# A change to a kernel

A Trainium2 kernel in raw Bass. Each change is traced through the code before it is run; then its result is given, and at the end why.

## The inputs

From the reference program:

~~~python
kernel_name = 'mk_metaformer_d2_conv_nchw256_r4_a5b920'
~~~

The reference program's inputs, by name, type and shape:

~~~text
x: float32 [16, 64, 56, 56]
L0_conv_w_l: float32 [1, 16, 3, 3, 3]
L0_conv_b_l: float32 [1]
L0_conv_w_r: float32 [1, 16, 3, 3, 3]
L0_conv_b_r: float32 [1]
L0_ffn_Wg: float32 [64, 8]
L0_ffn_bg: float32 [8]
L0_ffn_W1: float32 [8, 64, 256]
L0_ffn_b1: float32 [8, 256]
L0_ffn_W2: float32 [8, 256, 64]
L0_ffn_b2: float32 [8, 64]
L1_conv_weights: float32 [36864, 1]
L1_conv_real_scaling_factor: float32 [1, 64, 1, 1]
L1_ffn_Wr: float32 [64, 8]
L1_ffn_br: float32 [8]
L1_ffn_W1: float32 [8, 64, 128]
L1_ffn_b1: float32 [8, 128]
L1_ffn_W2: float32 [8, 128, 64]
L1_ffn_b2: float32 [8, 64]
L1_ffn_gamma: float32 [64]
L1_ffn_beta: float32 [64]
~~~

## The kernel

This version passes the check below. Parts that the changes do not touch are left out, as marked.

~~~python
from contextlib import ExitStack
import concourse.bass as bass
from concourse import mybir
F32 = mybir.dt.float32
F32R = mybir.dt.float32r
BF16 = mybir.dt.bfloat16
I32 = mybir.dt.int32
ALU = mybir.AluOpType
ACT = mybir.ActivationFunctionType
AX = mybir.AxisListType
P = 128
T, C, HH, WW = 16, 64, 56, 56
PIX = HH * WW
NP = T // 2
ROWS = 8
KT = HH // ROWS
NT = NP * KT
TW = ROWS * WW
SUB = 4
GW = TW // SUB
HALF = 16
E = 8
# ... lines 23 to 29 left out
ST = 32
DT = NT - ST
CHUNK = 8
NCH = ST // CHUNK
CG = CHUNK * SUB * 2
NPR = E * (E - 1) // 2
BT = 256
NB = -(-((ST * TW * 2 + NPR * (BT - 1)) // BT) // 4) * 4
ROWW = C + 2
SUBW = 2 * ROWW + 2 * E
# ... lines 40 to 42 left out
ROUND = 12582912.0
EPS_C, EPS_T = 1e-6, 1e-5
def build(nc, A, out):
    top = ExitStack()
    semaphores = []
    def sem(ctx, name):
        s = ctx.enter_context(nc.semaphore(name))
        semaphores.append(s)
        return s
    def sbuf(ctx, name, shape, dt=F32):
        return ctx.enter_context(nc.sbuf_tensor(name, shape, dt))
    def psum(ctx, name, shape, dt=F32):
        return ctx.enter_context(nc.psum_tensor(name, shape, dt))
# ... lines 56 to 59 left out
    Z = dram("scr_gated", [NT + 2 * KT, 4 * HALF, TW])
    XN2 = dram("scr_xn2", [DT, P, TW])
    WT = dram("scr_wtok", [DT, 2 * E, TW])
    ROWS_OF = dram("scr_rows", [ST, GW, SUB * SUBW])
    XS = dram("scr_sorted", [NB * BT, ROWW])
    YS = dram("scr_sorted_out", [NB * BT, C])
    PID = dram("scr_pair_of_block", [GW, 2], I32)
# ... lines 67 to 69 left out
    X = sbuf(top, "X", [P, NT, TW])
# ... lines 71 to 80 left out
    def wait(engine, s, value):
        if not isinstance(value, int) or value > 0:
            engine.wait_ge(s, value)
# ... lines 84 to 94 left out
        def __init__(self, ctx, tag, nx, nv, depth=2, group=0, xc=None, split=None):
# ... lines 96 to 178 left out
    with top:
        moe0 = ExitStack()
# ... lines 181 to 293 left out
                def _(dve):
                    dve.memset(EPS[:, 0:1], EPS_C).then_inc(eps_set, 1)
                    dve.memset(EPS[:, 1:2], EPS_T).then_inc(eps_set, 1)
                    def step(n, m):
                        ln.dve_newton(dve, n, m, EPS_C)
                        wait(dve, xn_stored[m % 4], 8 * (n - m % 4))
                        wait(dve, part_ready, n - 3)
                        wait(dve, added, n - 3)
                        ln.dve_scale(dve, n, m, xn[:, m % 4])
                    every_tile(dve, step, UNIT, 0)
                @block.gpsimd
                def _(pool):
                    pool.memset(zero[:], 0.0).then_inc(zero_set, 1)
                    def step(n, m):
                        pool.wait_ge(ln.normed, n + 1)
                        x = tile(X, n)
                        pool.tensor_tensor(x, x, xn[:, m % 4], ALU.add).then_inc(added, 1)
                    every_tile(pool, step, UNIT, 0)
        with ExitStack() as ctx:
# ... lines 313 to 319 left out
            with nc.Block() as block:
# ... lines 321 to 336 left out
                def _(pool):
                    pool.memset(gt[:], 0.0).then_inc(zeroed, 1)
                @block.vector
                def _(dve):
                    for h in range(2):
                        for r in (0, HH + 1):
                            dve.memset(pb[h][:, r, :], 0.0).then_inc(zeroed, 1)
                    dve.wait_ge(z_in, 16 * NP)
                    for k in range(KT):
                        for f in range(4):
                            dve.wait_ge(spread, 4 * k + f + 1)
                            dve.tensor_tensor(z[:, f, k], bps[:, f, 0:TW], z[:, f, k], ALU.mult).then_inc(gated, 1)
# ... lines 349 to 371 left out
                def _(act):
                    act.wait_ge(zeroed, 5)
                    act.wait_ge(loaded, 16 * (4 + NP))
                    for k in range(KT):
                        act.wait_ge(summed, k + 1)
                        if k >= 2:
                            act.wait_ge(spread, 4 * (k - 1))
                        act.activation(gt[0:2 * T, k % 2], gps[:, k % 2, 0:TW], ACT.Tanh, bias=gb[:]).then_inc(tanhed, 1)
        gates.close()
        LG = sbuf(moe0, "logits", [GW, DT * SUB * 2, E])
        pos = sbuf(moe0, "position", [GW, ST * SUB * 2], I32)
        pw = sbuf(moe0, "pair_weights", [GW, ST * SUB * 2, 2])
        hs = sbuf(moe0, "hidden", [P, 2 * CH0, 2, TW])
        onehot = hs[0:GW].rearrange("p k a w -> p (k a w)").bitcast(BF16)\
            .rearrange("p (c j g) -> p c j g", c=NCH, j=NPR)
        rank = sbuf(moe0, "rank", [GW, NCH, CG])
# ... lines 388 to 396 stand in the diff
            xn = sbuf(ctx, "xn2", [P, 4, TW])
            raw = sbuf(ctx, "rows", [GW, 2, SUB, SUBW])
            lgs = sbuf(ctx, "sparse_logits", [GW, 2, CG, E])
            down_from = sbuf(ctx, "down_from", [GW, CG, E])
            key = sbuf(ctx, "rank_key", [GW, CG, E])
            rest = sbuf(ctx, "rank_rest", [GW, CG, E])
            top = sbuf(ctx, "rank_top", [GW, 2, CG])
            who = sbuf(ctx, "rank_who", [GW, 2, CG])
            hi = sbuf(ctx, "rank_hi", [GW, CG])
# ... lines 406 to 421 stand in the diff
                    def load(n, b):
# ... lines 423 to 438 stand in the diff
                            load(n, n // 4 % 2)
                        if ST <= n - 5 < NT:
                            sp.wait_ge(ln.normed, n - 4)
                            sp.dma_start(XN2[n - 5 - ST], xn[:, (n - 5) % 4]).then_inc(xn_stored[(n - 5) % 4], 16)
                        if 0 <= n - 6 < ST:
                            sp.wait_ge(raw_done, 2 * (n - 6) + 2)
                            sp.dma_start(ROWS_OF[n - 6], raw[:, n % 2].rearrange("p s w -> p (s w)"))\
                                .then_inc(raw_stored[n % 2], 16)
                    for b in range(4):
# ... lines 448 to 467 stand in the diff
                            wait(pe, raw_done, 2 * n + h - 1)
                            for s in range(2):
                                cols = slice(GW * (2 * h + s), GW * (2 * h + s) + GW)
                                if n < ST:
                                    mm = pe.matmul(rows_half(h)[:, s], xn[:, n % 4, cols], rg[:], start=True, stop=True)
                                else:
# ... lines 474 to 485 stand in the diff
                def _(act):
                    def copy_rows(n):
                        wait(act, lg_done, n - 1)
                        wait(act, raw_stored[n % 2], 16 * (min(n, ST) // 2))
                        for h in range(2):
                            act.wait_ge(rows_ready, 2 * n + h + 1)
                            if n < ST:
                                act.activation(raw[:, n % 2, 2 * h:2 * h + 2], rows_half(h), ACT.Copy).then_inc(raw_done, 1)
                            else:
                                act.activation(raw[:, n % 2, 2 * h:2 * h + 2, 2 * ROWW:], rows_half(h)[:, :, 2 * ROWW:],
                                               ACT.Copy).then_inc(raw_done, 1)
                    for n in range(NT + 5):
                        if 0 <= n - 1 < NT:
                            ln.act_square(act, n - 1, n - 1)
                        if 0 <= n - 2 < NT:
# ... lines 501 to 515 stand in the diff
                            k = n % CHUNK * SUB * 2
                            to = lgs[:, n // CHUNK % 2, k:k + SUB * 2, :]
                        else:
                            to = LG[:, (n - ST) * SUB * 2:(n - ST + 1) * SUB * 2, :]
                        dve.tensor_tensor(to.rearrange("p (s i) e -> p s (i e)", i=2), raw[:, n % 2, :, 2 * ROWW:],
                                          bg[:].rearrange("p (s i) e -> p s (i e)", i=2), ALU.add).then_inc(lg_done, 1)
                    def norm(n):
                        ln.dve_newton(dve, n, n, EPS_T)
                        wait(dve, rows_ready, 2 * (n - 3))
# ... lines 525 to 527 left out
                    def rank_step(c, s):
                        L = lgs[:, c % 2]
# ... lines 530 to 555 left out
                        elif s == 13:
                            ins = dve.tensor_tensor(lo[:], who[:, 0], who[:, 1], ALU.min)
                        elif s == 14:
                            ins = dve.scalar_tensor_tensor(out=code[:], in0=hi[:], scalar=float(E), in1=lo[:],
                                                           op0=ALU.mult, op1=ALU.add)
                        elif s == 15:
                            ins = dve.tensor_tensor(onehot[:, c], code[:].unsqueeze(1).broadcast_to(table),
                                                    code_of[:].unsqueeze(2).broadcast_to(table), ALU.is_equal)
                        elif s == 16:
                            o = onehot[:, c].rearrange("p j g -> p (j g)")
                            ins = dve.tensor_tensor_scan(seen[:].rearrange("p j g -> p (j g)"), o, o, 0.0, ALU.add, ALU.max)
                        elif s == 17:
                            ins = dve.tensor_copy(ends[:, c], seen[:, :, CG - 1])
                        elif s == 18:
                            ins = dve.tensor_tensor(seen[:], seen[:], onehot[:, c], ALU.mult)
# ... lines 571 to 581 stand in the diff
                            keep_logits(n - 6)
                        c, k = divmod(n - CHUNK - 6, CHUNK)
                        if 0 <= c < NCH:
# ... lines 585 to 590 stand in the diff
        w2 = sbuf(moe0, "w2", [P, E, CH0, C])
        b1 = sbuf(moe0, "b1", [P, E, CH0])
        b2 = sbuf(moe0, "b2", [P, E])
        S = sbuf(moe0, "tokens", [P, 2, TW])
        WB = sbuf(moe0, "w_bc", [P, 2, E, TW])
        countdown = sbuf(moe0, "countdown", [GW, G, E])
# ... lines 597 to 604 left out
        ident = sbuf(moe0, "ident", [P, P])
        wst = sbuf(moe0, "w_stage", [GW, 2, SUB, 32])
        wtt = sbuf(moe0, "w_strips", [P, 2, GW])
        wps = psum(moe0, "w_psum", [P, 2, 512])
        consts, prepared, top2_done, tanh_done, transposed, copied = (
            sem(moe0, "p4_" + s) for s in ("consts", "prepared", "top2", "tanh", "transposed", "copied"))
        tok_in = [sem(moe0, f"p4_tok{b}") for b in range(2)]
        wb_in = [sem(moe0, f"p4_wb{b}") for b in range(2)]
        wt_stored = [sem(moe0, f"p4_wt_stored{b}") for b in range(2)]
        SN = E * CH0
        NU = DT // 2
        TOP2_STEPS = 17
        GAP_STEP = 11
# ... lines 618 to 620 left out
        def load_tokens(sp, n, b):
            sp.dma_start(S[:, b], XN2[bass.ds(n, 1)].rearrange("o p w -> (o p) w")).then_inc(tok_in[b], 16)
        def load_weights(sp, n, b):
            for a in range(2):
                sp.dma_start(WB[C * a:C * a + C, b], WT[bass.ds(n, 1), E * a:E * a + E]
                             .rearrange("o e w -> (o e) w").partition_broadcast(C)).then_inc(wb_in[b], 16)
        def store_weights(sp, u):
            for b in range(2):
                sp.wait_ge(copied, 2 * u + b + 1)
                for s in range(SUB):
                    sp.dma_start(WT[bass.ds(2 * u + b, 1), :, GW * s:GW * (s + 1)]
                                 .rearrange("o r w -> (o r) w"), wtt[32 * s:32 * s + 2 * E, b])\
                        .then_inc(wt_stored[b], 16)
        def transpose_weights(pe, u):
            pe.wait_ge(top2_done, TOP2_STEPS * (u + 1))
            wait(pe, copied, 2 * u)
            for b in range(2):
                pe.transpose(weights_psum(b), wst[:, b].rearrange("p s r -> p (s r)"), ident[0:GW, 0:GW])\
                    .then_inc(transposed, 1)
        def tanh(act, u):
            act.wait_ge(top2_done, TOP2_STEPS * u + GAP_STEP + 1)
            act.activation(th[:], gap[:], ACT.Tanh, scale=0.5).then_inc(tanh_done, 1)
        def copy_weights(act, u):
            for b in range(2):
                act.wait_ge(transposed, 2 * u + 2)
                wait(act, wt_stored[b], 16 * SUB * u)
                act.activation(wtt[:, b], weights_psum(b), ACT.Copy).then_inc(copied, 1)
# ... lines 648 to 651 left out
        def top2_step(dve, u, s):
            L = LG[:, bass.ds(u * G, G), :]
# ... lines 654 to 668 left out
            elif s == 5:
                ins = dve.scalar_tensor_tensor(out=rest[:], in0=chosen[:, 0], scalar=-3.0e38, in1=L,
                                               op0=ALU.mult, op1=ALU.add)
            elif s == GAP_STEP:
                ins = dve.tensor_tensor(gap[:], best[:, 0], best[:, 1], ALU.subtract)
            elif s in (12, 13):
                if s == 12:
                    dve.wait_ge(tanh_done, u + 1)
                ins = dve.tensor_scalar(w12[:, s - 12], th[:], 0.5 if s == 12 else -0.5, 0.5, ALU.mult, ALU.add)
            elif s in (14, 15):
                ins = dve.tensor_tensor(chosen[:, s - 14], chosen[:, s - 14],
                                        w12[:, s - 14].unsqueeze(2).broadcast_to(over), ALU.mult)
            else:
                wait(dve, transposed, 2 * u)
# ... lines 683 to 795 stand in the diff
            xs = sbuf(ctx, "block_tokens", [P, 2, BT])
            ys = sbuf(ctx, "block_out", [P, 2, BT])
            share = sbuf(ctx, "block_shares", [P, 4, 2, 2])
# ... lines 799 to 814 stand in the diff
            got = [sem(ctx, f"p4s_got{b}") for b in range(4)]
            D1 = NU // 2
            ONE = SUB * SUBW
# ... lines 818 to 843 left out
            def turned_at(u, k, late):
                g, r = divmod(16 * (u - D1) + k - 3 - late, 3)
                return g if r == 0 and 0 <= g < ST - 1 else None
# ... lines 847 to 874 stand in the diff
                                       yo[:, n % 2].rearrange("p s c -> p (s c)")).then_inc(y_out[n % 2], 16)
                    for b in range(2):
                        pool.wait_ge(y_out[b], 16 * NB // 2)
                    for k in range(ST):
                        wait(pool, turned, k - 3)
                        for g in range(SUB * 2):
                            i = SUB * 2 * k + g
                            pool.indirect_dma_start(gathered(k)[:, C * g:C * g + C], None, YS,
                                                    bass.IndirectOffsetOnAxis(pos[:, i:i + 1], 0)).then_inc(got[k % 4], 16)
                @block.sync
                def _(sp):
# ... lines 886 to 900 left out
                    def step(n, m):
# ... lines 902 to 905 left out
                            sp.wait_ge(turn, n + 2)
                            load_rows(n + 5, (m + 1) % 4)
# ... lines 908 to 914 stand in the diff
                            refill(u, b)
                    store_weights(sp, D1)
                    refill(D1 - 1, 0)
                    sp.wait_ge(pid_in, 16)
                    sp.wait_ge(sent, 16 * ST * SUB * 2)
# ... lines 920 to 933 left out
                def _(pe):
# ... lines 935 to 1008 left out
                    def step(n, m):
# ... lines 1010 to 1016 left out
                        for c in range(CH0):
                            if in_blocks(n):
# ... lines 1019 to 1025 stand in the diff
                    pe.wait_ge(weighted, E * 2 * D1)
                    tokens_wait(0, 0)
                    turn_tokens(0, 0)
# ... lines 1029 to 1039 left out
                def _(act):
# ... lines 1041 to 1062 left out
                    def step(n, m):
                        if in_blocks(n - 1):
                            block_out(n - 1, (m - 1) % 4)
# ... lines 1066 to 1071 stand in the diff
                    every_block(act, step)
                    for u in range(D1, NU):
                        body(u, u + 2 < NU, u + 1 < NU)
                @block.vector
                def _(dve):
                    def add_back(g):
                        dve.wait_ge(turned, g + 1)
# ... lines 1079 to 1106 left out
                    def weigh_rows(n, m):
                        dve.wait_ge(back, n + 1)
                        wait(dve, y_out[m % 2], 8 * (n - m % 2))
                        for s in range(2):
                            dve.tensor_scalar(part[:, m % 2, s], back_psum(s)[:, C:2 * C],
                                              share[:, m % 4, s, 1:2], None, ALU.mult).then_inc(part_done, 1)
                        for s in range(2):
                            dve.wait_ge(part_done, 2 * n + s + 1)
                            dve.scalar_tensor_tensor(out=yo[:, m % 2, s], in0=back_psum(s)[:, 0:C],
                                                     scalar=share[:, m % 4, s, 0:1], in1=part[:, m % 2, s],
                                                     op0=ALU.mult, op1=ALU.add).then_inc(yo_done, 1)
                    def step(n, m):
                        if in_blocks(n + 2):
# ... lines 1120 to 1125 stand in the diff
                    every_block(dve, step)
                    for u in range(D1, NU):
                        body(u, u + 2 < NU)
                    add_back(ST - 1)
        moe0.close()
        with ExitStack() as ctx:
# ... lines 1132 to 1139 left out
            cps = psum(ctx, "conv_psum", [P, 2, 512])
# ... lines 1141 to 1310 left out
                    def link(ins, mark=None):
                        steps[0] += 1
                        ins.then_inc(s_v, 1)
                        dve.wait_ge(s_v, steps[0])
                        marks[mark] = steps[0]
# ... lines 1316 to 1319 left out
                        link(dve.tensor_tensor(t3["shift"][:], src[:], bc(mx[:]), ALU.subtract), mark)
# ... lines 1321 to 1329 left out
                    link(dve.tensor_copy(t3["rank"][:], t3["iota"][:]))
# ... lines 1331 to 1362 left out
                def _(act):
                    for n, mark in enumerate(("exp1", "exp2")):
                        act.wait_ge(s_v, marks[mark])
                        act.activation(t3["ex"][:], t3["shift"][:], ACT.Exp).then_inc(s_a, 1)
                    act.wait_ge(s_v, marks["exp3"])
                    act.activation(ee[:], dd[:], ACT.Exp).then_inc(s_a, 1)
# ... lines 1369 to 1381 left out
                def _(pool):
                    pool.sem_clear(first_stages)
                @block.sync
                def _(sp):
                    sp.dma_start(wr[0:C, :], A["w_route"]).then_inc(consts, 16)
                    sp.dma_start(wr[C:P, :], A["w_route"]).then_inc(consts, 16)
                    sp.dma_start(br[:].rearrange("p a e -> p (a e)"), A["b_route"].partition_broadcast(NP))\
                        .then_inc(consts, 16)
                    sp.wait_ge(s_v, marks["out"])
                    sp.dma_start(IDX, pidi[:].rearrange("p a s -> p (a s)")).then_inc(s_out, 16)
                    sp.dma_start(WSEL, wsel[:].rearrange("p a s -> p (a s)")).then_inc(s_out, 16)
                    sp.wait_ge(s_out, 32)
# ... lines 1394 to 1455 left out
                    def load_tokens(p, b, k):
                        sp.dma_start(u[:, b, k], XN4[bass.ds(KT * p + k, 1)].rearrange("o p w -> (o p) w"))\
                            .then_inc(tok_in[b][k], 16)
# ... lines 1459 to 1571 left out
                def _(pool):
                    def second(p, k):
                        pool.wait_ge(q_done, KT * p + k + 1)
                        pool.tensor_tensor(sq[:, k], sq[:, k], r[:, k], ALU.mult).then_inc(q2_done, 1)
                    def pair(p, b, last):
                        for k in range(KT):
                            second(p, k)
                    every_pair(pool, pair)
# ... lines 1580 to 1639 left out
def kernel(**inputs):
# ... lines 1641 to 1645 left out
    def zeros(*shape):
        return np.zeros(shape, f)
# ... lines 1648 to 1650 left out
        for im in range(2):
# ... lines 1652 to 1671 left out
    for im in range(2):
        w_gate[im, :, im] = v["L0_ffn_Wg"]
        conv_w[im, :, :, im] = v["L1_conv_weights"].reshape(C, C, 9).transpose(1, 2, 0)
    rows_gate = zeros(P, SUBW)
    for im in range(2):
# ... lines 1677 to 1682 stand in the diff
    a["before"] = np.triu(np.ones((GW, GW), f), 1)
    first, second = v["L0_ffn_W1"], v["L0_ffn_W2"].reshape(E, CH0, P, C).transpose(0, 2, 1, 3)
    pair_w = zeros(NPR, P, PWC)
# ... lines 1686 to 1693 left out
    w1 = v["L0_ffn_W1"].transpose(1, 0, 2).reshape(C, E * H0)
# ... lines 1695 to 1707 left out
    block = np.kron(np.eye(2), np.ones((C, C))) / C
# ... lines 1709 to 1717 left out
~~~

## The check

Each version is built for the chip and then run in the instruction-level simulator with its race detector on. The run must end, and the outputs must be finite and agree with the reference within bounds. A version can fail by a data race, a semaphore race, a deadlock, NaN or inf, wrong values, a read of memory that it has not written, or a refusal by the build. The simulator fills memory that was never written with NaN and refuses most reads of bytes that still belong to an earlier tile.

## Change 1, to the kernel above

~~~diff
--- before.py
+++ after.py
@@ -388,9 +388,31 @@
         ends = sbuf(moe0, "scan_ends", [GW, NCH, NPR])
         gaps = sbuf(moe0, "pair_gap", [GW, NCH * CG])
         lower = sbuf(moe0, "first_is_lower", [GW, NCH * CG])
+        move = sbuf(moe0, "moved_rows", [GW, 2, 2, SUB * SUBW])
+        sent, fixed = sem(moe0, "p4s_sent"), sem(moe0, "p4s_fixed")
+        rows_in = [sem(moe0, f"p4s_rows{b}") for b in range(2)]
+        NJ = ST // 2
+        EARLY = 2
+        def fetch(pool, j):
+            wait(pool, sent, 16 * 2 * SUB * 2 * (j - 1))
+            pool.dma_start(move[:, j % 2], ROWS_OF[2 * j:2 * j + 2].rearrange("t p w -> p t w"))\
+                .then_inc(rows_in[j % 2], 16)
+        def send(pool, j):
+            pool.wait_ge(rows_in[j % 2], 16 * (j // 2 + 1))
+            rows_ = move[:, j % 2].rearrange("p t (s w) -> p (t s) w", w=SUBW)
+            for im in range(2):
+                at = ROWW * im + C
+                pool.tensor_copy(rows_[:, :, at:at + 2],
+                                 pw[:, 16 * j:16 * j + 16, :].rearrange("p (q i) v -> p q i v", i=2)[:, :, im])\
+                    .then_inc(fixed, 1)
+            pool.wait_ge(fixed, 2 * j + 2)
+            for g in range(16):
+                sub, im = divmod(g, 2)
+                pool.indirect_dma_start(XS, bass.IndirectOffsetOnAxis(pos[:, 16 * j + g:16 * j + g + 1], 0),
+                                        rows_[:, sub, ROWW * im:ROWW * im + ROWW], None).then_inc(sent, 16)
         with ExitStack() as ctx:
-            zs = sbuf(ctx, "shifted", [P, 2, 4, TW])
-            zo = sbuf(ctx, "own", [P, 2, 4, TW])
+            win = sbuf(ctx, "shifted_and_own", [P, 2, 4, TW])
+            sel = sbuf(ctx, "shift_sel", [P, P])
             rg = sbuf(ctx, "rows_gate", [P, SUBW])
             bg = sbuf(ctx, "b_gate", [GW, SUB * 2, E])
             code_of = sbuf(ctx, "pair_code", [GW, NPR])
@@ -406,16 +428,40 @@
             lo = sbuf(ctx, "rank_lo", [GW, CG])
             code = sbuf(ctx, "rank_code", [GW, CG])
             seen = sbuf(ctx, "rank_seen", [GW, NPR, CG])
+            lane = sbuf(ctx, "lane", [GW, 2])
+            before = sbuf(ctx, "before", [GW, GW])
+            ones = sbuf(ctx, "ones_gw", [GW, GW])
+            row = sbuf(ctx, "row_counts", [GW, NCH, NPR])
+            nb = sbuf(ctx, "pair_blocks", [GW, 3, NPR])
+            end_b = sbuf(ctx, "pair_end", [GW, NPR])
+            beg_b = sbuf(ctx, "pair_begin", [GW, NPR])
+            base = sbuf(ctx, "pair_base", [GW, NCH, NPR])
+            found = sbuf(ctx, "base_found", [GW, CG])
+            signed = sbuf(ctx, "half_tanh", [GW, NCH * CG])
+            thp = sbuf(ctx, "pair_tanh", [GW, NCH * CG])
+            past = sbuf(ctx, "pairs_past", [GW, NPR])
+            pidf = sbuf(ctx, "pair_of_block", [GW, 2])
+            pidi = sbuf(ctx, "pair_of_block_i", [GW, 2], I32)
             rps = psum(ctx, "rows_psum", [P, 2, 512])
-            ln = Norm(ctx, "ln2", 4, 2)
-            consts, zeroed, moved, added, rows_ready, raw_done, lg_done, rank_done = (
-                sem(ctx, "p3_" + s) for s in ("consts", "zeroed", "moved", "added", "rows_ready", "raw", "lg_done", "rank"))
+            dps = psum(ctx, "shift_psum", [P, 512])
+            ln = Norm(ctx, "ln2", 3, 2)
+            consts, prepared, shifted, added, rows_ready, raw_done, lg_done, rank_done = (
+                sem(ctx, "p3_" + s) for s in ("consts", "prepared", "shifted", "added", "rows_ready", "raw", "lg_done", "rank"))
+            place_done, counted, thp_done, pid_out = (sem(ctx, "p3_" + s) for s in ("place", "counted", "tanh", "pid"))
             z_in = [sem(ctx, f"p3_z{b}") for b in range(2)]
             xn_stored = [sem(ctx, f"p3_xn_stored{b}") for b in range(4)]
             raw_stored = [sem(ctx, f"p3_raw_stored{b}") for b in range(2)]
             RANK_STEPS = 20
+            RANKED = CHUNK * (NCH + 1) + 5
+            COUNT_STEPS, WEIGHT_STEPS, BASE_STEPS, PID_STEPS = 2, 3, 9, 5
+            BASED = COUNT_STEPS + WEIGHT_STEPS + BASE_STEPS
+            PLACED = BASED + 3 * NCH
+            PLACE_STEPS = PLACED + PID_STEPS
+            COUNT_AT = 2 * SUBW
             def rows_half(h):
                 return rps[0:GW, h, 0:2 * SUBW].rearrange("p (s w) -> p s w", w=SUBW)
+            before_of = rps[0:GW, 0, COUNT_AT:COUNT_AT + NCH * NPR].rearrange("p (c j) -> p c j", j=NPR)
+            total_of = rps[0:GW, 0, COUNT_AT + NCH * NPR:COUNT_AT + NCH * NPR + NPR]
             with nc.Block() as block:
                 @block.sync
                 def _(sp):
@@ -423,16 +469,18 @@
                         def gated(tile_of, a, c0, c1):
                             return Z[tile_of:tile_of + 4, 2 * HALF * a + c0:2 * HALF * a + c1].rearrange("k c w -> c k w")
                         left, right = (0, HALF), (HALF, 2 * HALF)
-                        for a in range(2):
-                            sp.dma_start(zo[C * a:C * a + 2 * HALF, b], gated(n + KT, a, 0, 2 * HALF)).then_inc(z_in[b], 16)
-                        sp.dma_start(zs[0:HALF, b], gated(n + KT, 1, *left)).then_inc(z_in[b], 16)
-                        sp.dma_start(zs[HALF:2 * HALF, b], gated(n, 1, *right)).then_inc(z_in[b], 16)
-                        sp.dma_start(zs[C:C + HALF, b], gated(n + 2 * KT, 0, *left)).then_inc(z_in[b], 16)
-                        sp.dma_start(zs[C + HALF:C + 2 * HALF, b], gated(n + KT, 0, *right)).then_inc(z_in[b], 16)
+                        sp.dma_start(win[C:P, b], Z[n + KT:n + KT + 4].rearrange("k c w -> c k w")).then_inc(z_in[b], 16)
+                        sp.dma_start(win[0:HALF, b], gated(n + KT, 1, *left)).then_inc(z_in[b], 16)
+                        sp.dma_start(win[HALF:2 * HALF, b], gated(n, 1, *right)).then_inc(z_in[b], 16)
+                        sp.dma_start(win[2 * HALF:3 * HALF, b], gated(n + 2 * KT, 0, *left)).then_inc(z_in[b], 16)
+                        sp.dma_start(win[3 * HALF:C, b], gated(n + KT, 0, *right)).then_inc(z_in[b], 16)
+                    sp.dma_start(sel[:], A["shift_sel"]).then_inc(consts, 16)
                     sp.dma_start(rg[:], A["rows_gate"]).then_inc(consts, 16)
                     sp.dma_start(bg[:].rearrange("p s e -> p (s e)"), A["b_gate"].partition_broadcast(GW))\
                         .then_inc(consts, 16)
                     sp.dma_start(code_of[:], A["pair_code"].partition_broadcast(GW)).then_inc(consts, 16)
+                    sp.dma_start(before[:], A["before"]).then_inc(consts, 16)
+                    sp.dma_start(lane[:], A["lane"]).then_inc(consts, 16)
                     for n in range(NT + 6):
                         if n % 4 == 0 and n < NT:
                             wait(sp, added, n - 4)
@@ -448,20 +496,37 @@
                         sp.wait_ge(xn_stored[b], 16 * DT // 4)
                     for b in range(2):
                         sp.wait_ge(raw_stored[b], 16 * ST // 2)
+                    sp.wait_ge(place_done, PLACE_STEPS)
+                    sp.dma_start(PID, pidi[:]).then_inc(pid_out, 16)
+                    sp.wait_ge(pid_out, 16)
                 @block.gpsimd
                 def _(pool):
-                    for b in range(2):
-                        for a in range(2):
-                            pool.memset(zs[C * a + 2 * HALF:C * (a + 1), b], 0.0).then_inc(zeroed, 1)
-                    pool.wait_ge(zeroed, 8 + E)
-                    for n in range(NT):
-                        if n % 4 == 0:
-                            pool.wait_ge(z_in[n // 4 % 2], 96 * (n // 8 + 1))
-                        d = zs[:, n // 4 % 2, n % 4]
-                        pool.tensor_tensor(d, d, zo[:, n // 4 % 2, n % 4], ALU.subtract).then_inc(moved, 1)
+                    def stored_rows(j):
+                        for b in range(2):
+                            pool.wait_ge(raw_stored[b], 16 * (j + 1))
+                    stored_rows(0)
+                    fetch(pool, 0)
+                    for j in range(EARLY):
+                        stored_rows(j + 1)
+                        fetch(pool, j + 1)
+                        pool.wait_ge(place_done, BASED + 3 * (2 * j // CHUNK) + 3)
+                        send(pool, j)
                 @block.tensor
                 def _(pe):
-                    pe.wait_ge(consts, 48)
+                    pe.wait_ge(consts, 96)
+                    def shift(n):
+                        if n % 4 == 0:
+                            pe.wait_ge(z_in[n // 4 % 2], 80 * (n // 8 + 1))
+                        pe.matmul(dps[:, 0:TW], sel[:], win[:, n // 4 % 2, n % 4], start=True, stop=True).then_inc(shifted, 1)
+                    def count_rows():
+                        pe.wait_ge(place_done, COUNT_STEPS)
+                        for c in range(NCH):
+                            mm = pe.matmul(before_of[:, c], before[:], row[:, c], start=True, stop=(c == 0))
+                            for d in range(c):
+                                mm = pe.matmul(before_of[:, c], ones[:], row[:, d], start=False, stop=(d == c - 1))
+                        for c in range(NCH):
+                            mm = pe.matmul(total_of, ones[:], row[:, c], start=(c == 0), stop=(c == NCH - 1))
+                        mm.then_inc(counted, 1)
                     def rows_of(n):
                         pe.wait_ge(ln.normed, n + 1)
                         for h in range(2):
@@ -474,12 +539,17 @@
                                     mm = pe.matmul(rows_half(h)[:, s, 2 * ROWW:], xn[:, n % 4, cols], rg[:, 2 * ROWW:],
                                                    start=True, stop=True)
                             mm.then_inc(rows_ready, 1)
+                    shift(0)
                     for n in range(NT + 4):
                         if 0 <= n - 2 < NT:
                             ln.pe_var(pe, n - 2, n - 2)
+                        if n == RANKED + 2:
+                            count_rows()
                         if n < NT:
                             pe.wait_ge(added, n + 1)
                             ln.pe_centre(pe, n, n, tile(X, n))
+                        if n + 1 < NT:
+                            shift(n + 1)
                         if 0 <= n - 4 < NT:
                             rows_of(n - 4)
                 @block.scalar
@@ -501,15 +571,16 @@
                             ln.act_seed(act, n - 2, n - 2, 1)
                         if 0 <= n - 5 < NT:
                             copy_rows(n - 5)
+                        if n == RANKED:
+                            act.wait_ge(rank_done, RANK_STEPS * NCH)
+                            act.activation(thp[:], gaps[:], ACT.Tanh, scale=0.5).then_inc(thp_done, 1)
                 @block.vector
                 def _(dve):
-                    for b in range(2):
-                        for a in range(2):
-                            dve.memset(zo[C * a + 2 * HALF:C * (a + 1), b], 0.0).then_inc(zeroed, 1)
                     for e in range(E):
-                        dve.memset(down_from[:, :, e], float(E - e)).then_inc(zeroed, 1)
-                    dve.wait_ge(zeroed, 8 + E)
-                    dve.wait_ge(consts, 48)
+                        dve.memset(down_from[:, :, e], float(E - e)).then_inc(prepared, 1)
+                    dve.memset(ones[:], 1.0).then_inc(prepared, 1)
+                    dve.wait_ge(prepared, E + 1)
+                    dve.wait_ge(consts, 96)
                     def keep_logits(n):
                         dve.wait_ge(raw_done, 2 * n + 2)
                         if n < ST:
@@ -571,11 +642,73 @@
                         else:
                             ins = dve.tensor_reduce(rank[:, c], seen[:].rearrange("p j g -> p g j"), AX.X, ALU.add)
                         ins.then_inc(rank_done, 1)
+                    def place_step(s):
+                        if s == 0:
+                            dve.wait_ge(rank_done, RANK_STEPS * NCH)
+                        wait(dve, place_done, s)
+                        b = s - COUNT_STEPS - WEIGHT_STEPS
+                        c, t = divmod(s - BASED, 3)
+                        k, v = divmod(s - PLACED, 2)
+                        if s == 0:
+                            ins = dve.tensor_copy(row[:, :, 0], ends[:, :, 0])
+                        elif s == 1:
+                            ins = dve.tensor_tensor(row[:, :, 1:], ends[:, :, 1:], ends[:, :, :NPR - 1], ALU.subtract)
+                        elif s == 2:
+                            dve.wait_ge(thp_done, 1)
+                            ins = dve.scalar_tensor_tensor(out=signed[:], in0=lower[:], scalar=-0.5, in1=thp[:],
+                                                           op0=ALU.add, op1=ALU.mult)
+                        elif s == 3:
+                            ins = dve.tensor_scalar(pw[:, :, 0], signed[:], 0.5, None, ALU.add)
+                        elif s == 4:
+                            ins = dve.tensor_scalar(pw[:, :, 1], signed[:], -1.0, 0.5, ALU.mult, ALU.add)
+                        elif b == 0:
+                            dve.wait_ge(counted, 1)
+                            ins = dve.tensor_scalar(nb[:, 0], total_of, 1.0 / BT, 0.5 - 0.5 / BT, ALU.mult, ALU.add)
+                        elif b == 1:
+                            ins = dve.tensor_scalar(nb[:, 1], nb[:, 0], ROUND, None, ALU.add)
+                        elif b == 2:
+                            ins = dve.tensor_scalar(nb[:, 2], nb[:, 1], -ROUND, None, ALU.add)
+                        elif b == 3:
+                            ins = dve.tensor_tensor_scan(end_b[:], nb[:, 2], nb[:, 2], 0.0, ALU.add, ALU.max)
+                        elif b == 4:
+                            ins = dve.tensor_tensor(beg_b[:], end_b[:], nb[:, 2], ALU.subtract)
+                        elif b == 5:
+                            ins = dve.tensor_scalar(beg_b[:], beg_b[:], float(BT), -1.0, ALU.mult, ALU.add)
+                        elif b == 6:
+                            ins = dve.tensor_copy(base[:, :, 0], before_of[:, :, 0])
+                        elif b == 7:
+                            ins = dve.tensor_tensor(base[:, :, 1:], before_of[:, :, 1:], ends[:, :, :NPR - 1], ALU.subtract)
+                        elif b == 8:
+                            ins = dve.tensor_tensor(base[:], base[:], beg_b[:].unsqueeze(1).broadcast_to([GW, NCH, NPR]),
+                                                    ALU.add)
+                        elif s < PLACED and t == 0:
+                            ins = dve.tensor_tensor(seen[:], onehot[:, c],
+                                                    base[:, c].unsqueeze(2).broadcast_to([GW, NPR, CG]), ALU.mult)
+                        elif s < PLACED and t == 1:
+                            ins = dve.tensor_reduce(found[:], seen[:].rearrange("p j g -> p g j"), AX.X, ALU.add)
+                        elif s < PLACED:
+                            ins = dve.tensor_tensor(pos[:, CG * c:CG * c + CG], found[:], rank[:, c], ALU.add)
+                        elif k < 2 and v == 0:
+                            ins = dve.tensor_scalar(past[:], end_b[:], lane[:, k:k + 1], None, ALU.is_le)
+                        elif k < 2:
+                            ins = dve.tensor_reduce(pidf[:, k:k + 1], past[:], AX.X, ALU.add)
+                        else:
+                            ins = dve.tensor_scalar(pidi[:], pidf[:], float(NPR - 1), None, ALU.min)
+                        ins.then_inc(place_done, 1)
+                    def placed_at(n):
+                        if n == RANKED + 1:
+                            return range(0, COUNT_STEPS + WEIGHT_STEPS)
+                        if n == RANKED + 2:
+                            return range(COUNT_STEPS + WEIGHT_STEPS, BASED + 3)
+                        if RANKED + 3 <= n < RANKED + 2 + NCH:
+                            c = n - RANKED - 2
+                            return range(BASED + 3 * c, BASED + 3 * c + 3)
+                        return range(PLACED, PLACE_STEPS) if n == RANKED + 2 + NCH else range(0)
                     for n in range(NT + 6):
                         if n < NT:
                             x = tile(X, n)
-                            dve.wait_ge(moved, n + 1)
-                            dve.tensor_tensor(x, x, zs[:, n // 4 % 2, n % 4], ALU.add).then_inc(added, 1)
+                            dve.wait_ge(shifted, n + 1)
+                            dve.tensor_tensor(x, x, dps[:, 0:TW], ALU.add).then_inc(added, 1)
                         if 0 <= n - 3 < NT:
                             norm(n - 3)
                         if 0 <= n - 6 < NT:
@@ -585,6 +718,8 @@
                             for s in range(RANK_STEPS):
                                 if s * CHUNK // RANK_STEPS == k:
                                     rank_step(c, s)
+                        for s in placed_at(n):
+                            place_step(s)
         first_stages = range(semaphores[1].num, semaphores[-1].num + 1)
         G = 2 * SUB * 2
         w1 = sbuf(moe0, "w1", [P, E * H0])
@@ -683,113 +818,6 @@
                 ins = dve.tensor_tensor(stage_of_experts(), by_tile(chosen[:, 0]), by_tile(chosen[:, 1]), ALU.add)
             ins.then_inc(top2_done, 1)
         with ExitStack() as ctx:
-            lane = sbuf(ctx, "lane", [GW, 2])
-            before = sbuf(ctx, "before", [GW, GW])
-            ones = sbuf(ctx, "ones_gw", [GW, GW])
-            row = sbuf(ctx, "row_counts", [GW, NCH, NPR])
-            nb = sbuf(ctx, "pair_blocks", [GW, 3, NPR])
-            end_b = sbuf(ctx, "pair_end", [GW, NPR])
-            beg_b = sbuf(ctx, "pair_begin", [GW, NPR])
-            base = sbuf(ctx, "pair_base", [GW, NCH, NPR])
-            look = sbuf(ctx, "base_lookup", [GW, 2, NPR, CG])
-            found = sbuf(ctx, "base_found", [GW, 2, CG])
-            signed = sbuf(ctx, "half_tanh", [GW, NCH * CG])
-            thp = sbuf(ctx, "pair_tanh", [GW, NCH * CG])
-            past = sbuf(ctx, "pairs_past", [GW, 2, NPR])
-            pidf = sbuf(ctx, "pair_of_block", [GW, 2])
-            pidi = sbuf(ctx, "pair_of_block_i", [GW, 2], I32)
-            cps = psum(ctx, "counts_psum", [P, 2, 512])
-            rank_in, v_done, counted, thp_done, pid_out = (
-                sem(ctx, "p3b_" + s) for s in ("in", "v", "counted", "tanh", "pid"))
-            marks = {}
-            with nc.Block() as block:
-                @block.vector
-                def _(dve):
-                    steps = [0]
-                    def link(ins, mark=None):
-                        steps[0] += 1
-                        ins.then_inc(v_done, 1)
-                        dve.wait_ge(v_done, steps[0])
-                        marks[mark] = steps[0]
-                    for e in range(E):
-                        dve.memset(countdown[:, :, e], float(E - e)).then_inc(prepared, 1)
-                    dve.memset(wst[:], 0.0).then_inc(prepared, 1)
-                    dve.wait_ge(prepared, E + 1)
-                    link(dve.memset(ones[:], 1.0))
-                    link(dve.tensor_copy(row[:, :, 0], ends[:, :, 0]))
-                    link(dve.tensor_tensor(row[:, :, 1:], ends[:, :, 1:], ends[:, :, :NPR - 1], ALU.subtract), "rows")
-                    for s in range(GAP_STEP + 1):
-                        top2_step(dve, 0, s)
-                    before_of = cps[0:GW, 0, 0:NCH * NPR].rearrange("p (c j) -> p c j", j=NPR)
-                    dve.wait_ge(rank_in, 32)
-                    dve.wait_ge(counted, 2)
-                    link(dve.tensor_scalar(nb[:, 0], cps[0:GW, 1, 0:NPR], 1.0 / BT, 0.5 - 0.5 / BT, ALU.mult, ALU.add))
-                    link(dve.tensor_scalar(nb[:, 1], nb[:, 0], ROUND, None, ALU.add))
-                    link(dve.tensor_scalar(nb[:, 2], nb[:, 1], -ROUND, None, ALU.add))
-                    link(dve.tensor_tensor_scan(end_b[:], nb[:, 2], nb[:, 2], 0.0, ALU.add, ALU.max), "ends")
-                    link(dve.tensor_tensor(beg_b[:], end_b[:], nb[:, 2], ALU.subtract))
-                    link(dve.tensor_scalar(beg_b[:], beg_b[:], float(BT), -1.0, ALU.mult, ALU.add))
-                    link(dve.tensor_copy(base[:, :, 0], before_of[:, :, 0]))
-                    link(dve.tensor_tensor(base[:, :, 1:], before_of[:, :, 1:], ends[:, :, :NPR - 1], ALU.subtract))
-                    link(dve.tensor_tensor(base[:], base[:], beg_b[:].unsqueeze(1).broadcast_to([GW, NCH, NPR]), ALU.add))
-                    for s in range(GAP_STEP + 1, TOP2_STEPS):
-                        top2_step(dve, 0, s)
-                    for c in range(NCH):
-                        link(dve.tensor_tensor(look[:, c % 2], onehot[:, c],
-                                               base[:, c].unsqueeze(2).broadcast_to([GW, NPR, CG]), ALU.mult))
-                        link(dve.tensor_reduce(found[:, c % 2], look[:, c % 2].rearrange("p j g -> p g j"), AX.X, ALU.add))
-                        link(dve.tensor_tensor(pos[:, CG * c:CG * c + CG], found[:, c % 2], rank[:, c], ALU.add))
-                    for k in range(2):
-                        link(dve.tensor_scalar(past[:, k], end_b[:], lane[:, k:k + 1], None, ALU.is_le))
-                        link(dve.tensor_reduce(pidf[:, k:k + 1], past[:, k], AX.X, ALU.add))
-                    link(dve.tensor_scalar(pidi[:], pidf[:], float(NPR - 1), None, ALU.min), "pid")
-                    dve.wait_ge(thp_done, 1)
-                    link(dve.scalar_tensor_tensor(out=signed[:], in0=lower[:], scalar=-0.5, in1=thp[:],
-                                                  op0=ALU.add, op1=ALU.mult))
-                    link(dve.tensor_scalar(pw[:, :, 0], signed[:], 0.5, None, ALU.add))
-                    link(dve.tensor_scalar(pw[:, :, 1], signed[:], -1.0, 0.5, ALU.mult, ALU.add))
-                    for s in range(TOP2_STEPS):
-                        top2_step(dve, 1, s)
-                @block.tensor
-                def _(pe):
-                    pe.wait_ge(rank_in, 32)
-                    pe.wait_ge(v_done, marks["rows"])
-                    o = cps[0:GW, 0, 0:NCH * NPR].rearrange("p (c j) -> p c j", j=NPR)
-                    for c in range(NCH):
-                        mm = pe.matmul(o[:, c], before[:], row[:, c], start=True, stop=(c == 0))
-                        for d in range(c):
-                            mm = pe.matmul(o[:, c], ones[:], row[:, d], start=False, stop=(d == c - 1))
-                    mm.then_inc(counted, 1)
-                    for c in range(NCH):
-                        mm = pe.matmul(cps[0:GW, 1, 0:NPR], ones[:], row[:, c], start=(c == 0), stop=(c == NCH - 1))
-                    mm.then_inc(counted, 1)
-                    pe.wait_ge(consts, 80)
-                    transpose_weights(pe, 0)
-                @block.scalar
-                def _(act):
-                    tanh(act, 0)
-                    act.activation(thp[:], gaps[:], ACT.Tanh, scale=0.5).then_inc(thp_done, 1)
-                    copy_weights(act, 0)
-                    tanh(act, 1)
-                @block.sync
-                def _(sp):
-                    sp.dma_start(before[:], A["before"]).then_inc(rank_in, 16)
-                    sp.dma_start(lane[:], A["lane"]).then_inc(rank_in, 16)
-                    sp.dma_start(ident[:], A["ident"]).then_inc(consts, 16)
-                    for b in range(2):
-                        load_tokens(sp, b, b)
-                    sp.dma_start(w1[:], A["w1"]).then_inc(consts, 16)
-                    sp.dma_start(b1[:], A["b1"]).then_inc(consts, 16)
-                    sp.dma_start(w2[:], A["w2"]).then_inc(consts, 16)
-                    sp.dma_start(b2[:], A["b2"]).then_inc(consts, 16)
-                    store_weights(sp, 0)
-                    for b in range(2):
-                        sp.wait_ge(wt_stored[b], 16 * SUB)
-                        load_weights(sp, b, b)
-                    sp.wait_ge(v_done, marks["pid"])
-                    sp.dma_start(PID, pidi[:]).then_inc(pid_out, 16)
-                    sp.wait_ge(pid_out, 16)
-        with ExitStack() as ctx:
             pr = sbuf(ctx, "weighted", [P, 2, TW])
             wpb = sbuf(ctx, "block_weights", [P, 4, PWC])
             tkb = sbuf(ctx, "block_rows", [P, 4, 2, ROWW])
@@ -799,16 +827,13 @@
             part = sbuf(ctx, "block_part", [P, 2, 2, C])
             yo = sbuf(ctx, "block_rows_out", [P, 2, 2, C])
             pidr = sbuf(ctx, "pair_of_block_r", [1, 2 * GW], I32)
-            move = sbuf(ctx, "moved_rows", [GW, 2, 2, SUB * SUBW])
             hp = psum(ctx, "hidden_psum", [P, 2, 2, 512])
             yp = psum(ctx, "y_psum", [P, 2, 512])
             up_done, gelu_done, down_done, weighted, summed = (
                 sem(ctx, "p4_" + s) for s in ("up", "gelu", "down", "weighted", "summed"))
-            pid_in, sent, fixed, turned, turned_in = (
-                sem(ctx, "p4s_" + s) for s in ("pid", "sent", "fixed", "turned", "turned_added"))
+            pid_in, turned, turned_in = (sem(ctx, "p4s_" + s) for s in ("pid", "turned", "turned_added"))
             turn, share_done, xs_done, b_up, b_gelu, b_down, ys_done, back, part_done, yo_done = (
                 sem(ctx, "p4s_" + s) for s in ("turn", "share", "xs", "up", "gelu", "down", "ys", "back", "part", "yo"))
-            rows_in = [sem(ctx, f"p4s_rows{b}") for b in range(2)]
             wp_in = [sem(ctx, f"p4s_w{b}") for b in range(4)]
             tk_in = [sem(ctx, f"p4s_tok{b}") for b in range(4)]
             y_out = [sem(ctx, f"p4s_y{b}") for b in range(2)]
@@ -847,28 +872,10 @@
             with nc.Block() as block:
                 @block.gpsimd
                 def _(pool):
-                    def fetch(j):
-                        wait(pool, sent, 16 * 2 * SUB * 2 * (j - 1))
-                        pool.dma_start(move[:, j % 2], ROWS_OF[2 * j:2 * j + 2].rearrange("t p w -> p t w"))\
-                            .then_inc(rows_in[j % 2], 16)
-                    def send(j):
-                        pool.wait_ge(rows_in[j % 2], 16 * (j // 2 + 1))
-                        rows_ = move[:, j % 2].rearrange("p t (s w) -> p (t s) w", w=SUBW)
-                        for im in range(2):
-                            at = ROWW * im + C
-                            pool.tensor_copy(rows_[:, :, at:at + 2],
-                                             pw[:, 16 * j:16 * j + 16, :].rearrange("p (q i) v -> p q i v", i=2)[:, :, im])\
-                                .then_inc(fixed, 1)
-                        pool.wait_ge(fixed, 2 * j + 2)
-                        for g in range(16):
-                            sub, im = divmod(g, 2)
-                            pool.indirect_dma_start(XS, bass.IndirectOffsetOnAxis(pos[:, 16 * j + g:16 * j + g + 1], 0),
-                                                    rows_[:, sub, ROWW * im:ROWW * im + ROWW], None).then_inc(sent, 16)
-                    fetch(0)
-                    for j in range(ST // 2):
-                        if j + 1 < ST // 2:
-                            fetch(j + 1)
-                        send(j)
+                    for j in range(EARLY, NJ):
+                        if j + 1 < NJ:
+                            fetch(pool, j + 1)
+                        send(pool, j)
                     for n in range(NB):
                         pool.wait_ge(yo_done, 2 * n + 2)
                         pool.dma_start(YS.rearrange("(n p s) c -> n p (s c)", p=P, s=2)[n],
@@ -908,7 +915,18 @@
                         if in_blocks(n + 3):
                             wait(sp, ys_done, n)
                             load_block(n + 3, (m + 3) % 4)
+                    sp.dma_start(w1[:], A["w1"]).then_inc(consts, 16)
+                    for b in range(2):
+                        load_tokens(sp, b, b)
+                    sp.dma_start(b1[:], A["b1"]).then_inc(consts, 16)
+                    sp.dma_start(ident[:], A["ident"]).then_inc(consts, 16)
+                    sp.dma_start(w2[:], A["w2"]).then_inc(consts, 16)
+                    sp.dma_start(b2[:], A["b2"]).then_inc(consts, 16)
                     sp.dma_start(pidr[:], PID.rearrange("(o p) k -> o (p k)", o=1)).then_inc(pid_in, 16)
+                    store_weights(sp, 0)
+                    for b in range(2):
+                        sp.wait_ge(wt_stored[b], 16 * SUB)
+                        load_weights(sp, b, b)
                     for u in units(sp, D1 - 1):
                         store_weights(sp, u + 1)
                         for b in range(2):
@@ -1019,7 +1037,9 @@
                                 block_down(n, m, c)
                         if in_blocks(n - 1):
                             turn_out(n - 1, (m - 1) % 4)
+                    pe.wait_ge(consts, 80)
                     ups(0, 0, 0)
+                    transpose_weights(pe, 0)
                     for u in units(pe, D1 - 1):
                         body(u)
                     body(D1 - 1, ahead=False)
@@ -1066,6 +1086,10 @@
                         for c in range(CH0):
                             if in_blocks(n + 1):
                                 block_gelu(n + 1, m + 1, c)
+                    tanh(act, 0)
+                    act.wait_ge(consts, 80)
+                    copy_weights(act, 0)
+                    tanh(act, 1)
                     dense_before(act, body)
                     for c in range(CH0):
                         block_gelu(0, 0, c)
@@ -1120,6 +1144,14 @@
                             keep_tokens(n + 2, m + 2)
                         if in_blocks(n - 1):
                             weigh_rows(n - 1, (m - 1) % 4)
+                    for e in range(E):
+                        dve.memset(countdown[:, :, e], float(E - e)).then_inc(prepared, 1)
+                    dve.memset(wst[:], 0.0).then_inc(prepared, 1)
+                    dve.wait_ge(prepared, E + 1)
+                    for u in range(2):
+                        for s in range(TOP2_STEPS):
+                            top2_step(dve, u, s)
+                    dve.wait_ge(consts, 80)
                     dense_before(dve, body)
                     keep_tokens(0, 0)
                     keep_tokens(1, 1)
@@ -1677,6 +1709,11 @@
         rows_gate[C * im:C * im + C, ROWW * im:ROWW * im + C] = np.eye(C)
     rows_gate[:, 2 * ROWW:] = w_gate.reshape(P, 2 * E)
     a["rows_gate"] = rows_gate
+    shift_sel = zeros(2, 2, 2 * HALF, 2, C)
+    for im in range(2):
+        shift_sel[0, im, :, im, :2 * HALF] = np.eye(2 * HALF)
+        shift_sel[1, im, :, im, :2 * HALF] = -np.eye(2 * HALF)
+    a["shift_sel"] = shift_sel.reshape(P, P)
     pairs = [(x, y) for x in range(E) for y in range(x + 1, E)]
     a["pair_code"] = np.array([(E - x) * E + E - y for x, y in pairs], f)
     a["lane"] = np.arange(2 * GW, dtype=f).reshape(GW, 2)
~~~

### Trace

1. Hunks in order.
   - Hunk 1 moves `move`, `sent`, `fixed`, `rows_in`, `fetch` and `send` to `moe0`, and merges `zs`/`zo` into `win` plus `sel`.
   - Hunk 2 brings the placement buffers into the stage, adds `dps`, drops Norm from 4 to 3, adds four semaphores, and puts `before_of`/`total_of` in `rps[0:GW, 0, 296:...]`.
   - Hunk 3 makes five loads per window and six constants.
   - Hunk 4 has Pool fetch and send early, and adds PE `shift` and `count_rows`.
   - Hunk 5 places these on PE; hunk 6 adds the tanh of `gaps` on ACT, and DVE sets `ones`.
   - Hunks 7 and 8 add `place_step`, `placed_at` and the add from `dps`.
   - Hunk 9 removes the counting block.
   - The remaining hunks move its loads, transpose, tanh and top-2 into the main block, start Pool's loop at `EARLY`, and add the `shift_sel` input.

2. Constants. NT=56, ST=32, DT=24, GW=112, SUBW=148, NPR=28, NCH=4, CG=64, RANKED=45, BASED=14, PLACED=26, PLACE_STEPS=31. `COUNT_AT`=296, `before_of` is columns 296..407, `total_of` is 408..435. This fits the 512 columns of bank 0, next to `rows_half(0)` at 0..295.

3. Space. PSUM needs `rps` 2 and `dps` 1. If Norm takes nx+nv banks, as 4+2+2=8 fitted before, 3+2+3 is 8 again. In SBUF one 14336-byte buffer goes. The additions are `move` 9472, `sel` 512, `signed` and `thp` 2048, and about 2.7 KiB of small ones, so the growth is under 1 KiB. The full total cannot be formed from the printed lines.

4. Shift matmul. Are the rows right? `win` partition 64h+32·im+c matches `shift_sel[h, im, c, im, c]`, and the output column is 64·im+c. Window rows 0..15 take `gated(n + KT, 1, left)`, as `zs[0:HALF]` did, and rows 32..47 take what `zs[C:C+HALF]` had. Half 1 carries -1 for the own tile. Columns for channels 32..63 are zero, as the memsets gave. Every K row of `win` is loaded: 64+4·16=128. Values agree.

5. Window semaphores. Five DMAs give 80, and PE waits `80 * (n // 8 + 1)`. Reload of a slot at n=8 waits `added` 4, hence tile 3 is added and its `shift` done, which is the last reader of slot 0. At n=52 the wait is 48, covering tiles 44..47. Bank `dps`: `shift(n + 1)` follows PE's `added >= n + 1`, so DVE has finished reading tile n. DVE waits `shifted >= n + 1`. Both directions are closed.

6. Constants and `ones`. Six loads give 96. `ones` is counted in `prepared` E+1=9, which DVE waits before any `place_done`, so PE's `place_done >= 2` covers it.

7. Placement schedule. DVE n=46 runs s=0..4, n=47 runs 5..16, n=48..50 run 17..25, n=51 runs 26..30. That is 31 steps. Rank chunk 3 ends at n=14+31=45, giving 80, so `seen` is free. Every step waits `place_done >= s`, so the same-engine reads are ordered.

8. Deadlock around n=45..47? ACT n=45 waits rank 80, which DVE n=45 supplies using raw 80 (ACT n=44) and seed 42. PE n=47 waits `place_done` 2 from DVE n=46, which needs `shift(46)` (PE n=45), seed 43 and raw 82 (both ACT n=45, before ACT's wait). DVE n=47 needs `shift(47)` from PE n=46, and then `counted`. There is no cycle in the printed waits. The Norm internals are left out.

9. Bank 0, PE against ACT. Who orders `count_rows` with ACT's copies? PE n=46 ends with `rows_of(42)`, whose waits are raw_done 83 and 84, so ACT has copied tile 41. Then PE n=47 does `ln.pe_var(45)` and `count_rows`, which waits only `place_done >= 2`. DVE n=46 reached that through `keep_logits(40)`, raw_done 82. Tile 42's first half is read by ACT in `copy_rows(42)` at ACT n=47, once `rows_ready >= 85`. That is raw increment 85, and nothing before `count_rows` waits for it. Moreover ACT n=47 runs `act_seed(45)` first, which by its role follows `pe_var(45)`, the instruction just before `count_rows`. The two are released together.

10. Does the separation of columns help? ACT reads columns below 296 and PE writes 296..435, on the same partitions 0..111 of the same bank. The Trainium skill's PSUM page says two engines on one bank and quadrant at once collide even at disjoint columns, with corrupted reads, and asks for a guard by bank. The existing wait `2 * n + h - 1` guards exactly that way, one half per bank; `count_rows` has no such wait.

11. Bank 0, PE against DVE. At n=47 DVE increments `added` 48, then runs norm(44), logits 41, and reads `total_of` (s=5) and `before_of` (s=11, 12). PE after `counted` takes `added` 48, `pe_centre(47)`, `shift(48)` and `rows_of(43)`: normed 44 is already met and raw_done 85 comes from ACT. It writes bank 0 with no wait for `place_done` 13. `rows_of(44)` is not possible while DVE reads: normed 45 comes before the place steps, but PE n=48 first waits `added` 49, which follows them. So one tile's write is unordered with these DVE reads.

12. Accumulation bits. Are the counts themselves right? Each `before_of[:, c]` group finishes before the next `start=True`, and `total_of` accumulates over four consecutive matmuls. Row matmuls with start clear bits, not data. Values would be right if no collision occurred.

13. Early sends. `fetch(1)` waits tiles 2 and 3. `fetch(2)` waits `sent` 256 before reusing slot 0. `send` waits `place_done` 17, which covers chunk 0's `pos` and all of `pw`. The main block resumes with fetch(3) at `sent` 512. The final 4096 equals 16·32·8. `move` and `pos` outlive the stage. The filling of XS before this is left out.

14. Main block. Five constants give 80. PE `transpose_weights(0)` needs top2 17; ACT `tanh(0)` needs 12; `copy_weights(0)` needs transposed 2; `tanh(1)` then serves DVE's second pass. SP's `store_weights(0)` follows the loads. `onehot`, which lies over `hs`, is no longer read. `sem_clear(first_stages)` now includes `sent`, but follows `moe0.close()`.

15. Weighing. Shift, semaphore counts and early sends hold as far as printed. The faults are in bank 0 of `rps`: first `count_rows` against `copy_rows(42)`, then `rows_of(43)` against DVE's reads of the counts. No semaphore orders either pair. The forecast is a data race reported as a PSUM bank conflict; the doubt is whether the detector works by bank or only by bytes.

Verdict before the run: it fails with a data race (chance of passing: 34 in 100).

### Result

The version failed with a data race.

~~~text
PsumBankConflict: PSUM bank conflict (core 0): Activation READ(rows_psum) and the earlier PE WRITE(rows_psum) both use PSUM bank 0, partitions 0-31, and nothing orders them: the earlier instruction is PE instruction #1181 and engine Activation is only synchronized with PE instructions through #1167.
Prior Instruction I-2452 :  PE Matmult out=[dt.float32@rows_psum_set+408:[[1024, 112], [1, 28]]] in=[dt.float32@row_counts_set+84:[[112, 112], [1, 28]], dt.float32@ones_gw_set:[[112, 112], [1, 112]]] start_tensor_calc=False stop_tensor_calc=True tile_size=(128, 128) tile_position=(0, 0)  update:S[p3_counted]++1
Current Instruction I-3233 : ACT Activation wait:S[p3_rows_ready]>=85 out=[dt.float32@rows_set+132:[[1184, 112], [148, 2], [1, 16]]] in=[dt.float32@rows_psum_set+132:[[1024, 112], [148, 2], [1, 16]], 0, 1, 0] func=ActivationFunctionType.Copy  update:S[p3_raw]++1
~~~

## Trying a fix

Step 9 found it: PE #1181 is the last `total_of` matmul, at 408, and Activation reads tile 42 at `p3_rows_ready` 85. `count_rows` needs `raw_done` 85. Step 11's pair needs `place_done` 13 before `rows_of(43)`; with no spare bank (step 3), waits are the cure.

~~~diff
--- before.py
+++ after.py
@@ -521,4 +521,5 @@
                     def count_rows():
                         pe.wait_ge(place_done, COUNT_STEPS)
+                        pe.wait_ge(raw_done, 2 * (RANKED - 3) + 1)
                         for c in range(NCH):
                             mm = pe.matmul(before_of[:, c], before[:], row[:, c], start=True, stop=(c == 0))
@@ -551,4 +552,6 @@
                         if n + 1 < NT:
                             shift(n + 1)
+                        if n == RANKED + 2:
+                            pe.wait_ge(place_done, BASED - 1)
                         if 0 <= n - 4 < NT:
                             rows_of(n - 4)
~~~

ACT's read of tile 42 now precedes the count writes and, through `counted`, DVE's reads; those precede `rows_of(43)`. ACT reaches raw increment 85 using `pe_var(45)`, issued before the wait, and `lg_done` 41 from DVE n=46. DVE reaches `place_done` 13 without tile 43's rows, so no printed wait closes a cycle. What remains is the left-out Norm internals and faults in the main block that the first message hid. Chance of passing: 77 in 100.

The patched version passed the check.

The run confirms that the two waits order the bank and close no cycle; the patched version was not run on a chip. It is a cure: raw increment 85 and `place_done` 13 are the exact counts. It gives up the overlap of `rows_of(43)` with the place steps; no run tested that wait alone. "with no spare bank (step 3)" rests on left-out Norm lines, and `dps`, while no tile uses it, has room for the 140 columns.

## Why change 1 failed

The rule that decides is bank by bank: two engines on one PSUM bank and quadrant need an order, even at disjoint columns, as the Trainium skill's PSUM page says. Before the change the counts had their own tensor, `cps`, in a separate block after this stage. On trn2 the overlap raises PSUM_COLLISION and can corrupt the copied logits; overlap there is likely, not run.

The trace in hindsight. The forecast was right, and steps 9 and 10 decided it. The SBUF growth over the printed buffers comes to 440 bytes; what `Norm` holds is left out.

Step 3's PSUM sum was a guess about `Norm`, and step 9 leaned in part on its left-out waits. The result settles the doubt in step 15: the checker works by bank.

Step 11's second fault, `rows_of(43)` against DVE's reads of the counts, follows from the printed waits, but no message names it. The patched version orders it with its own wait. The trace missed a third pair: ACT's copy of tile 42 against DVE's reads. The wait for raw increment 85 orders that pair too, through `counted`. It also missed ACT's copy of tile 43 against the same DVE reads: `lg_done` 42 comes before the place steps that read the bank. The wait for `place_done` 13 orders that pair, through `rows_of(43)` and `rows_ready` 87.

To carry over. When a change places new matmul outputs in spare columns of a PSUM bank already in use, list every engine that reads or writes that bank. For each pair of accesses from two different engines to the same quadrant, find a chain of waits that orders them, whatever the columns.
